# Layer-0 expert loop on the tensor engine: all eight experts in one rolled loop, with the semaphore counts topped up on Pool and Vector

A Trainium2 kernel in raw Bass, reviewed for correctness before it was run.

## The reference

~~~python
import numpy as np
import jax
import jax.numpy as jnp
def _softmax(x, axis=-1):
    return jax.nn.softmax(x, axis=axis)
def _gelu(x):
    return jax.nn.gelu(x, approximate=True)
def _silu(x):
    return jax.nn.silu(x)
def _sigmoid(x):
    return jax.nn.sigmoid(x)
def _layernorm(x, axis=-1, eps=1e-05):
    m = jnp.mean(x, axis=axis, keepdims=True)
    v = jnp.var(x, axis=axis, keepdims=True)
    return (x - m) / jnp.sqrt(v + eps)
def _scatter_add(tgt, idx, src, axis=0):
    return tgt.at[idx].add(src)
def _segment_sum(src, seg, n):
    return jax.ops.segment_sum(src, seg, n)
kernel_name = 'mk_flamingo_gated_d2_seqx_r4_7173f2'
def setup_inputs(seed: int=0):
    np.random.seed(seed)
    _w = jnp.asarray
    def _rec_inputs():
        import jax
        import jax.numpy as jnp
        _rk = jax.random.key(seed)
        x = -0.000125 + 0.9999 * jax.random.normal(jax.random.fold_in(_rk, 1), (16, 128, 256), jnp.float32)
        _lenS = 128 - jax.random.randint(jax.random.fold_in(_rk, 7), (16,), 0, max(1, 128 // 4) + 1, jnp.int32)
        _lenS2 = 128 - jax.random.randint(jax.random.fold_in(_rk, 8), (16,), 0, max(1, 128 // 4) + 1, jnp.int32)
        _ctx_1024P = jax.random.normal(jax.random.fold_in(_rk, 11), (16, 16, 256), jnp.float32)
        _ctx_1024c = jax.random.dirichlet(jax.random.fold_in(_rk, 511), 0.3 * jnp.ones((16,), jnp.float32), (16, 128))
        _ctx_1024t = jnp.einsum('bsk,bkd->bsd', _ctx_1024c, _ctx_1024P)
        _ctx_1024t = _ctx_1024t * jax.lax.rsqrt(jnp.mean(jnp.square(_ctx_1024t)) + 1e-12) * 0.953939
        ctx_1024 = -1.52775e-05 + 0.999936 * (_ctx_1024t + 0.3 * jax.random.normal(jax.random.fold_in(_rk, 611), (16, 128, 256), jnp.float32))
        _validS = jnp.arange(128)[None, :] < _lenS[:, None]
        _validS2 = jnp.arange(128)[None, :] < _lenS2[:, None]
        _causal = jnp.tril(jnp.ones((128, 128), dtype=bool))
        mask_Bx1xS2_bk0 = jnp.logical_not(jnp.broadcast_to(_validS2[:, None, :], (16, 1, 128)))
        _g = jax.random.normal(jax.random.fold_in(_rk, 9001), (2, 2), jnp.float32)
        _g = jnp.sign(_g) * jnp.maximum(jnp.abs(_g), 1.0) + (_g == 0) * 1.0
        g_xattn = _g[0]
        g_ffn = _g[1]
        return (x, ctx_1024, mask_Bx1xS2_bk0, g_xattn, g_ffn)
    x, ctx_1024, mask_Bx1xS2_bk0, g_xattn, g_ffn = _rec_inputs()
    def _L0_xattn_setup():
        import jax, jax.numpy as jnp
        import numpy as np
        DECAY = 0.9
        key = jax.random.key(seed)
        k1, k2, k3 = jax.random.split(key, 3)
        B, S, D = (8, 1024, 256)
        q = jax.random.normal(k1, (B, S, D), dtype=jnp.float32)
        k = jax.random.normal(k2, (B, S, D), dtype=jnp.float32)
        v = jax.random.normal(k3, (B, S, D), dtype=jnp.float32)
        return {'q': q, 'k': k, 'v': v}
    _L0_xattn_all = _L0_xattn_setup()
    _L0_xattn_in = {k: v for k, v in _L0_xattn_all.items() if k in ()}
    del _L0_xattn_all
    def _L0_ffn_setup():
        import math
        import jax, jax.numpy as jnp
        import numpy as np
        B, T, H = (4, 512, 256)
        E, K, F = (8, 2, 512)
        CAP_FACTOR = 1.25
        def _moe_forward(x, Wg, W_in, W_out):
            b, t, h = x.shape
            xf = x.reshape(-1, h)
            S = xf.shape[0]
            C = int(math.ceil(K * S / E * CAP_FACTOR))
            logits = xf @ Wg
            probs = jax.nn.softmax(logits, axis=-1)
            top_vals, top_idx = jax.lax.top_k(probs, K)
            flat_idx = top_idx.T.reshape(-1)
            onehot = jax.nn.one_hot(flat_idx, E, dtype=jnp.int32)
            cum = jnp.cumsum(onehot, axis=0) - 1
            loc = jnp.take_along_axis(cum, flat_idx[:, None], axis=1)[:, 0]
            loc = loc.reshape(K, S).T
            keep = loc < C
            gates = top_vals * keep.astype(top_vals.dtype)
            denom = jnp.maximum(gates.sum(-1, keepdims=True), 1e-09)
            gates = gates / denom
            loc_c = jnp.where(keep, loc, C)
            e_flat = top_idx.reshape(-1)
            l_flat = loc_c.reshape(-1)
            xk = jnp.broadcast_to(xf[:, None, :], (S, K, h)).reshape(-1, h)
            xk = jnp.where(keep.reshape(-1, 1), xk, 0.0)
            buf = jnp.zeros((E, C + 1, h), x.dtype).at[e_flat, l_flat].set(xk)
            inp = buf[:, :C]
            hid = jnp.einsum('ech,ehf->ecf', inp, W_in)
            a, g = jnp.split(hid, 2, axis=-1)
            hid = jax.nn.gelu(a, approximate=False) * g
            out_e = jnp.einsum('ecf,efh->ech', hid, W_out)
            out_pad = jnp.concatenate([out_e, jnp.zeros((E, 1, h), out_e.dtype)], axis=1)
            gathered = out_pad[e_flat, l_flat].reshape(S, K, h)
            y = (gathered * gates[..., None]).sum(axis=1)
            return y.reshape(b, t, h)
        key = jax.random.key(seed)
        k1, k2, k3, k4 = jax.random.split(key, 4)
        x = jax.random.normal(k1, (B, T, H), dtype=jnp.float32)
        Wg = jax.random.normal(k2, (H, E), dtype=jnp.float32) * 0.02
        W_in = jax.random.normal(k3, (E, H, 2 * F), dtype=jnp.float32) * (1.0 / math.sqrt(H))
        W_out = jax.random.normal(k4, (E, F, H), dtype=jnp.float32) * (1.0 / math.sqrt(F))
        return {'x': x, 'Wg': Wg, 'W_in': W_in, 'W_out': W_out}
    _L0_ffn_all = _L0_ffn_setup()
    _L0_ffn_in = {k: v for k, v in _L0_ffn_all.items() if k in ('Wg', 'W_in', 'W_out')}
    del _L0_ffn_all
    def _L1_xattn_setup():
        import jax, jax.numpy as jnp
        import numpy as np
        B, S, E, D = (4, 512, 256, 256)
        NEG_INF = float('-inf')
        key = jax.random.key(seed)
        ks = jax.random.split(key, 10)
        query = jax.random.normal(ks[0], (B, S, E), dtype=jnp.float32)
        key_t = jax.random.normal(ks[1], (B, S, E), dtype=jnp.float32)
        value = jax.random.normal(ks[2], (B, S, E), dtype=jnp.float32)
        sc = 1.0 / np.sqrt(E)
        Wq = jax.random.uniform(ks[3], (D, E), jnp.float32, -sc, sc)
        bq = jax.random.uniform(ks[4], (D,), jnp.float32, -sc, sc)
        Wk = jax.random.uniform(ks[5], (D, E), jnp.float32, -sc, sc)
        bk = jax.random.uniform(ks[6], (D,), jnp.float32, -sc, sc)
        Wv = jax.random.uniform(ks[7], (D, E), jnp.float32, -sc, sc)
        bv = jax.random.uniform(ks[8], (D,), jnp.float32, -sc, sc)
        lengths = jax.random.randint(ks[9], (B, 1, 1), 1, S + 1)
        pos = jnp.arange(S)[None, None, :]
        padding_mask = pos >= lengths
        return {'query': query, 'key': key_t, 'value': value, 'Wq': Wq, 'bq': bq, 'Wk': Wk, 'bk': bk, 'Wv': Wv, 'bv': bv, 'padding_mask': padding_mask, 'look_ahead_mask': 1}
    _L1_xattn_all = _L1_xattn_setup()
    _L1_xattn_in = {k: v for k, v in _L1_xattn_all.items() if k in ('Wq', 'bq', 'Wk', 'bk', 'Wv', 'bv')}
    del _L1_xattn_all
    def _L1_ffn_setup():
        import jax, jax.numpy as jnp
        import numpy as np
        K = 2
        key = jax.random.key(seed)
        k1, k2, k3, k4 = jax.random.split(key, 4)
        B, S, D, E, F = (2, 256, 256, 8, 1024)
        x = jax.random.normal(k1, (B, S, D), dtype=jnp.float32)
        gate_w = jax.random.normal(k2, (E, D), dtype=jnp.float32) * (1.0 / np.sqrt(D))
        w1 = jax.random.normal(k3, (E, D, F), dtype=jnp.float32) * (1.0 / np.sqrt(D))
        w2 = jax.random.normal(k4, (E, F, D), dtype=jnp.float32) * (1.0 / np.sqrt(F))
        return {'x': x, 'gate_w': gate_w, 'w1': w1, 'w2': w2}
    _L1_ffn_all = _L1_ffn_setup()
    _L1_ffn_in = {k: v for k, v in _L1_ffn_all.items() if k in ('gate_w', 'w1', 'w2')}
    del _L1_ffn_all
    return {'x': x, 'ctx_1024': ctx_1024, 'mask_Bx1xS2_bk0': mask_Bx1xS2_bk0, 'g_xattn': g_xattn, 'g_ffn': g_ffn, 'L0_ffn_Wg': _L0_ffn_in['Wg'], 'L0_ffn_W_in': _L0_ffn_in['W_in'], 'L0_ffn_W_out': _L0_ffn_in['W_out'], 'L1_xattn_Wq': _L1_xattn_in['Wq'], 'L1_xattn_bq': _L1_xattn_in['bq'], 'L1_xattn_Wk': _L1_xattn_in['Wk'], 'L1_xattn_bk': _L1_xattn_in['bk'], 'L1_xattn_Wv': _L1_xattn_in['Wv'], 'L1_xattn_bv': _L1_xattn_in['bv'], 'L1_ffn_gate_w': _L1_ffn_in['gate_w'], 'L1_ffn_w1': _L1_ffn_in['w1'], 'L1_ffn_w2': _L1_ffn_in['w2']}
def reference(x, ctx_1024, mask_Bx1xS2_bk0, g_xattn, g_ffn, L0_ffn_Wg, L0_ffn_W_in, L0_ffn_W_out, L1_xattn_Wq, L1_xattn_bq, L1_xattn_Wk, L1_xattn_bk, L1_xattn_Wv, L1_xattn_bv, L1_ffn_gate_w, L1_ffn_w1, L1_ffn_w2):
    import jax
    import jax.numpy as jnp
    def _L0_xattn_ref(q, k, v):
        import jax, jax.numpy as jnp
        import numpy as np
        DECAY = 0.9
        kv = jnp.swapaxes(k * v, 0, 1)
        def step(r, kv_t):
            r = DECAY * r + kv_t
            return (r, r)
        r0 = jnp.zeros(q.shape[:1] + q.shape[2:], dtype=q.dtype)
        _, rs = jax.lax.scan(step, r0, kv)
        return q * jnp.swapaxes(rs, 0, 1)
    def _L0_ffn_ref(x, Wg, W_in, W_out):
        import math
        import jax, jax.numpy as jnp
        import numpy as np
        B, T, H = (4, 512, 256)
        E, K, F = (8, 2, 512)
        CAP_FACTOR = 1.25
        def _moe_forward(x, Wg, W_in, W_out):
            b, t, h = x.shape
            xf = x.reshape(-1, h)
            S = xf.shape[0]
            C = int(math.ceil(K * S / E * CAP_FACTOR))
            logits = xf @ Wg
            probs = jax.nn.softmax(logits, axis=-1)
            top_vals, top_idx = jax.lax.top_k(probs, K)
            flat_idx = top_idx.T.reshape(-1)
            onehot = jax.nn.one_hot(flat_idx, E, dtype=jnp.int32)
            cum = jnp.cumsum(onehot, axis=0) - 1
            loc = jnp.take_along_axis(cum, flat_idx[:, None], axis=1)[:, 0]
            loc = loc.reshape(K, S).T
            keep = loc < C
            gates = top_vals * keep.astype(top_vals.dtype)
            denom = jnp.maximum(gates.sum(-1, keepdims=True), 1e-09)
            gates = gates / denom
            loc_c = jnp.where(keep, loc, C)
            e_flat = top_idx.reshape(-1)
            l_flat = loc_c.reshape(-1)
            xk = jnp.broadcast_to(xf[:, None, :], (S, K, h)).reshape(-1, h)
            xk = jnp.where(keep.reshape(-1, 1), xk, 0.0)
            buf = jnp.zeros((E, C + 1, h), x.dtype).at[e_flat, l_flat].set(xk)
            inp = buf[:, :C]
            hid = jnp.einsum('ech,ehf->ecf', inp, W_in)
            a, g = jnp.split(hid, 2, axis=-1)
            hid = jax.nn.gelu(a, approximate=False) * g
            out_e = jnp.einsum('ecf,efh->ech', hid, W_out)
            out_pad = jnp.concatenate([out_e, jnp.zeros((E, 1, h), out_e.dtype)], axis=1)
            gathered = out_pad[e_flat, l_flat].reshape(S, K, h)
            y = (gathered * gates[..., None]).sum(axis=1)
            return y.reshape(b, t, h)
        return _moe_forward(x, Wg, W_in, W_out)
    def _L1_xattn_ref(query, key, value, Wq, bq, Wk, bk, Wv, bv, padding_mask, look_ahead_mask):
        import jax, jax.numpy as jnp
        import numpy as np
        B, S, E, D = (4, 512, 256, 256)
        NEG_INF = float('-inf')
        q = query @ Wq.T + bq
        k = key @ Wk.T + bk
        v = value @ Wv.T + bv
        scale = jnp.sqrt(jnp.asarray(q.shape[-1], q.dtype))
        qk = jnp.einsum('bqd,bkd->bqk', q, k) / scale
        if padding_mask is not None:
            qk = jnp.where(padding_mask, NEG_INF, qk)
        if look_ahead_mask:
            causal = jnp.where(jnp.tril(jnp.ones((q.shape[1], k.shape[1]), dtype=bool)), jnp.asarray(0.0, qk.dtype), jnp.asarray(NEG_INF, qk.dtype))
            qk = qk + causal
        attn = jax.nn.softmax(qk, axis=-1)
        return jnp.einsum('bqk,bkd->bqd', attn, v)
    def _L1_ffn_ref(x, gate_w, w1, w2):
        import jax, jax.numpy as jnp
        import numpy as np
        K = 2
        D = x.shape[-1]
        xt = x.reshape(-1, D)
        T = xt.shape[0]
        E = gate_w.shape[0]
        logits = jnp.einsum('td,ed->te', xt, gate_w)
        w_topk, sel = jax.lax.top_k(logits, K)
        w_topk = jax.nn.softmax(w_topk.astype(jnp.float32), axis=-1).astype(x.dtype)
        combine = jnp.zeros((T, E), dtype=x.dtype)
        combine = combine.at[jnp.arange(T)[:, None], sel].add(w_topk)
        h = jax.nn.silu(jnp.einsum('td,edf->tef', xt, w1))
        y = jnp.einsum('tef,efd->ted', h, w2)
        out = jnp.einsum('ted,te->td', y, combine)
        return out.reshape(x.shape)
    x = x + jnp.tanh(g_xattn[0]) * _L0_xattn_ref(_layernorm(x, axis=-1), ctx_1024, ctx_1024)
    x = x + jnp.tanh(g_ffn[0]) * _L0_ffn_ref(_layernorm(x, axis=-1), L0_ffn_Wg, L0_ffn_W_in, L0_ffn_W_out)
    x = x + jnp.tanh(g_xattn[1]) * _L1_xattn_ref(_layernorm(x, axis=-1), ctx_1024, ctx_1024, L1_xattn_Wq, L1_xattn_bq, L1_xattn_Wk, L1_xattn_bk, L1_xattn_Wv, L1_xattn_bv, mask_Bx1xS2_bk0, 1)
    x = x + jnp.tanh(g_ffn[1]) * _L1_ffn_ref(_layernorm(x, axis=-1), L1_ffn_gate_w, L1_ffn_w1, L1_ffn_w2)
    return x
_drawn_inputs = setup_inputs
def setup_inputs(seed=0):
    import zlib
    import numpy as np
    out = dict(_drawn_inputs(seed))
    spreads = {'g_ffn': (-1.0, 0.6)}
    factors = {'L1_xattn_Wq': 8.0,
     'L1_xattn_bq': 38.606,
     'L1_xattn_Wk': 8.0,
     'L1_xattn_bk': 64.0,
     'L1_xattn_bv': 8.0}
    for name, (base, spread) in spreads.items():
        noise = np.random.default_rng([zlib.crc32(name.encode()), seed]).standard_normal(out[name].shape)
        drawn = base * np.exp(spread * noise) if base else spread * noise
        out[name] = jnp.asarray(drawn.astype(out[name].dtype))
    for name, factor in factors.items():
        out[name] = (out[name] * factor).astype(out[name].dtype)
    return out
~~~

## The kernel before

This version passed the check below.

Parts that the change does not touch are left out, as marked.

~~~python
import math
from contextlib import ExitStack
import numpy as np
import concourse.bass as bass
from concourse import mybir
ALU = mybir.AluOpType
ACT = mybir.ActivationFunctionType
AX = mybir.AxisListType
F32 = mybir.dt.float32
F32R = mybir.dt.float32r
BF16 = mybir.dt.bfloat16
I32 = mybir.dt.int32
U32 = mybir.dt.uint32
U8 = mybir.dt.uint8
P = 128
NB, S, D = 16, 128, 256
T = NB * S
DC = D // P
E, K = 8, 2
QB = 4
NQ = NB // QB
QN = QB * P
NG = K * NB
F0 = 512
F1 = 1024
CAP = math.ceil(K * T / E * 1.25)
CT = CAP // P
TILES0 = E * CT
PAIRS = (CT + 1) // 2
FULL1 = K * T // P
TILES1 = FULL1 + E - 1
NA = max(TILES0, TILES1 + 1)
HALF = CAP // 2
FB0 = F0 // P
FB1 = F1 // P
PIECES = 4
STEPS0 = 2 * FB0
DG = D + K
LN_EPS = 1e-5
NEG = -1.0e30
WIN = DC * 2 * F0
WOUT0 = F0 // P * D
WOUT1 = F1 // P * D
SCALE = 1.0 / math.sqrt(D)
# ... lines 45 to 50 left out
CF_W = _at
CB = {"before": (0, P), "ones": (P, 2 * P), "group": (2 * P, 2 * P + NG)}
CB_W = 2 * P + NG
MAP_PARTS = 4
MAP_BLOCKS = 3
def constants():
# ... lines 57 to 64 left out
    put("reset", np.tile(np.arange(NG) > 0, E)[None, :])
# ... lines 66 to 75 left out
def build(nc, x, ctxt, mask, g_xattn, g_ffn, wg0, w_in, w_out, wq, bq, wk, bk, wvT, bv, wg1T, w1, w2, cf_d, out):
    with ExitStack() as ctx:
        def sb(name, shape, dt=F32):
            return ctx.enter_context(nc.sbuf_tensor(name, shape, dt))
        def sem(name):
            return ctx.enter_context(nc.semaphore(name))
        xn_rows = [nc.dram_tensor(f"xn_rows{layer}", [T, width], F32) for layer, width in ((0, D), (1, DG))]
        y_rows = nc.dram_tensor("y_rows", [K * T + NA * P, D], F32)
# ... lines 84 to 99 left out
        xg = sb("xg", [P, 2 * CT, D])
        ys = sb("ys", [P, 2 * CT, D])
        mask8 = sb("mask8", [P, NB * S], U8)
        wqkv = sb("wqkv", [P, 3, DC, D])
# ... lines 104 to 156 left out
        def psum(name):
            return ctx.enter_context(nc.psum_tensor(name, [P, 2, 512], F32))
        PA, PB, PC, PD = psum("PA"), psum("PB"), psum("PC"), psum("PD")
# ... lines 160 to 165 left out
        def tiles_of(pair):
            return range(2 * pair, min(2 * pair + 2, CT))
        def bank0(pair):
            return PB[:, pair % 2, 0:len(tiles_of(pair)) * D].rearrange("p (t c n) -> p t c n", c=DC, n=P)
# ... lines 170 to 175 left out
        def place(n, q):
            return n + (q if n == 3 else 0)
        def xn3(q):
            return 0 if q == NQ - 2 else 1
        def yk(q, k):
            return ((ys[:, 0:QB, :], ys[:, QB:2 * QB, :]),
                    (xg[:, 2 * CT - QB:2 * CT, :], ring[:, 0:QB * D].rearrange("p (b d) -> p b d", b=QB)))[q % 2][k]
        cf_in, cb_ready, g_in, small_in, mask_in = (sem(n) for n in (
            "cf_in", "cb_ready", "g_in", "small_in", "mask_in"))
# ... lines 185 to 204 left out
        win_hi, win_lo, wout_hi, wout_lo = [[sem(f"{n}{layer}") for layer in (0, 1)] for n in (
            "win_hi", "win_lo", "wout_hi", "wout_lo")]
        g0_in = [sem(f"g0_in{s}") for s in range(2 * CT)]
        s0_out = [sem(f"s0_out{s}") for s in range(2 * CT)]
        xt0_done, xt0_hi, xt0_lo, hid0_done, gelu_done, hid0_used, h0_hi, h0_lo = (sem(n) for n in (
            "xt0_done", "xt0_hi", "xt0_lo", "hid0_done", "gelu_done", "hid0_used", "h0_hi", "h0_lo"))
        y0_done, y0_evac, ys0_free = sem("y0_done"), sem("y0_evac"), sem("ys0_free")
        y_in = [sem(f"y_in{q}") for q in range(NQ)]
# ... lines 213 to 232 left out
        for q in range(NQ):
            for n in ("cT again", "bias", "v") if q == 0 else ("cT again", "v", "bias"):
                EV1[n, q] = len(EV1) + 1
        def early(t):
            return [t - 3] if 3 <= t < NQ else []
        def late(t):
            return {NQ: [NQ - 3, NQ - 2], NQ + 1: [NQ - 1]}.get(t, [])
# ... lines 240 to 244 left out
        VAR, COEF, XN = {}, {}, {}
# ... lines 246 to 259 left out
        TAB_EXPERT, TAB_SPLIT, TAB_LANDED, TAB_NUMBER = range(4)
# ... lines 261 to 275 left out
        def _(sp):
# ... lines 277 to 294 left out
            def load(layer, wanted, first):
                src, n = ((w_in_v, w_out_v), (w1_v, w2_v))[layer][1 - first], (DC, (FB0, FB1)[layer])[1 - first]
                dst = raw[:, 0:WIN] if first else raw[:, WIN:WIN + (WOUT0, WOUT1)[layer]]
                sp.dma_start(dst.rearrange("p (c f) -> p c f", c=n), src[wanted])\
                    .then_inc((win_in if first else wout_in)[layer], 16)
            load(0, 0, False)
            sp.wait_ge(zero_ready, 1)
# ... lines 302 to 306 left out
            sp.wait_ge(ret_done, NQ)
            load(0, 0, True)
            sp.wait_ge(xt0_done, PAIRS)
            for e in range(1, E):
                for hi, lo, first in ((win_hi[0], win_lo[0], True), (wout_hi[0], wout_lo[0], False)):
                    sp.wait_ge(hi, 2 * e)
                    sp.wait_ge(lo, 2 * e)
                    load(0, e, first)
            def fetch(q):
                for k in range(K):
                    sp.dma_start(yk(q, k), tiles(y_rows, k * T + q * QN, QB)).then_inc(y_in[q], 16)
            for hi, lo, first in ((win_hi[0], win_lo[0], True), (wout_hi[0], wout_lo[0], False)):
                sp.wait_ge(hi, 2 * E)
                sp.wait_ge(lo, 2 * E)
                load(1, 0, first)
            for s in range(2 * CT):
                sp.wait_ge(s0_out[s], 16 * E // 2)
            for q in range(NQ):
# ... lines 325 to 336 left out
            sp.wait_ge(tab_ready, 1)
            with sp.Fori(0, TILES1) as j:
                changes = sp.value_load(tabi[0:1, TAB_LANDED, bass.ds(j, 1)], min_val=0, max_val=16 * (E + 1))
                with sp.If(changes > 0):
                    e = sp.value_load(tabi[0:1, TAB_EXPERT, bass.ds(j, 1)], min_val=0, max_val=E - 1)
                    need = sp.value_load(tabi[0:1, TAB_SPLIT, bass.ds(j, 1)], min_val=1,
                                         max_val=PIECES * (TILES1 + 1))
                    for hi, lo, first in ((win_hi[1], win_lo[1], True), (wout_hi[1], wout_lo[1], False)):
                        sp.wait_ge(hi, need)
                        sp.wait_ge(lo, need)
                        load(1, e, first)
        @block.gpsimd
        def _(pool):
# ... lines 350 to 355 left out
                                   ALU.mult).then_inc(sq_ready, 1)
                if t == 0:
                    pool.wait_ge(cf_in, 16)
                    pool.wait_ge(small_in, 16 * 8)
                    for n, wide in enumerate((bq_wide, bk_wide)):
                        for k in range(DC):
                            ins = pool.tensor_tensor(wide[:, k, :], c("ones"),
                                                     bqk[:, n, k:k + 1].broadcast_to([P, P]), ALU.mult)
                    ins.then_inc(wide_ready, 1)
            def gather0(e, behind=None):
                for t in range(CT):
                    s = (e % 2) * CT + t
                    if behind is not None:
                        pool.wait_ge(hid0_done, behind * STEPS0 + t + 2)
                    pool.indirect_dma_start(xg[:, s, :], None, xn_rows[0].ap(), bass.IndirectOffsetOnAxis(
                        ap=row_x[:, e * CT + t:e * CT + t + 1], axis=0)).then_inc(g0_in[s], 16)
            def scatter0(e):
                for t in range(CT):
                    s = (e % 2) * CT + t
                    pool.wait_ge(y0_evac, 2 + e * CT + t + 1)
                    pool.indirect_dma_start(y_rows.ap(), bass.IndirectOffsetOnAxis(
                        ap=row_y[:, e * CT + t:e * CT + t + 1], axis=0), ys[:, s, :], None).then_inc(s0_out[s], 16)
                    if e >= 1:
                        pool.wait_ge(s0_out[s - CT if s >= CT else s + CT], 16 * ((e + 1) // 2))
                        pool.sem_inc(ys0_free, 1)
            def value_bias(q):
                pool.wait_ge(evac_done, EV1["v", q])
                v = vv[:, q * QB:(q + 1) * QB, :]
                pool.tensor_tensor(v, v, bvb[:, :].unsqueeze(1).broadcast_to([P, QB, D]), ALU.add)\
                    .then_inc(v_ready, 1)
            pool.wait_ge(rows_ready, 1)
            for n in range(2):
                pool.wait_ge(xn_out0[n], 16 * NQ // 2)
            pool.wait_ge(zero_out, 16 * K * NQ)
            gather0(0)
            gather0(1)
            value_bias(0)
            pool.wait_ge(target0_ready, 1)
            for e in range(E):
                if e + 2 < E:
                    pool.wait_ge(xt0_done, (e + 1) * PAIRS)
                    gather0(e + 2, behind=e)
                scatter0(e)
            def share(q):
                pool.wait_ge(y_in[q], 32)
                n = q * QB + QB - 1
                rows = [yk(q, k)[:, QB - 1, :] for k in range(K)]
                for k in range(K):
                    ins = pool.tensor_tensor(rows[k], rows[k], gates[:, k * NB + n:k * NB + n + 1]
                                             .broadcast_to([P, D]), ALU.mult)
                for k in range(K):
                    ins.then_inc(pool_chain, 1)
                    pool.wait_ge(pool_chain, q * K + k + 1)
                    ins = pool.tensor_tensor(xs[:, n, :], xs[:, n, :], rows[k], ALU.add)
                ins.then_inc(share_done, 1)
            pool.wait_ge(gates_ready, 1)
            value_bias(1)
            for q in range(NQ):
                share(q)
                if q + 2 < NQ:
                    value_bias(q + 2)
            def gather1(j):
                pool.indirect_dma_start(xg1[j % 2], None, xn_rows[1].ap(), bass.IndirectOffsetOnAxis(
                    ap=row_x[:, j:j + 1], axis=0)).then_inc(g1_in[j % 2], 16)
            pool.wait_ge(rows_ready, 2)
            for n, parts in ((0, 1), (1, NQ - 1)):
                pool.wait_ge(xn_out1[n], 16 * parts)
            pool.wait_ge(gate_out, 32)
            gather1(0)
            gather1(1)
            def gate1(j):
                pool.wait_ge(g1_in[j % 2], 16 * (j // 2 + 1))
                at = slot_gate[:, j:j + 1]
                pool.tensor_tensor(at, xg1[j % 2][:, D + 1:D + 2], second[:, j:j + 1], ALU.mult)                    .then_inc(pool_chain, 1)
                pool.wait_ge(pool_chain, NQ * K + j + 1)
                pool.tensor_tensor(at, at, xg1[j % 2][:, D:D + 1], ALU.add).then_inc(slot_gate_ready, 1)
                pool.wait_ge(slot_gate_ready, j + 1)
            def scatter1(j):
                pool.wait_ge(y1_evac, 2 + j + 1)
                pool.indirect_dma_start(out, bass.IndirectOffsetOnAxis(ap=row_o[:, j:j + 1], axis=0),
                                        ys[:, j % 2, :], None, compute_op=ALU.add).then_inc(s1_out[j % 2], 16)
            def free1(j):
                pool.wait_ge(s1_out[j % 2], 16 * (j // 2 + 1))
                pool.sem_inc(ys1_free, 1)
            def ahead1(j):
# ... lines 441 to 456 left out
            for j in range(FULL1, TILES1):
                with pool.If(needed > j):
                    ahead1(j)
                    scatter1(j)
                    free1(j)
        @block.scalar
        def _(act):
# ... lines 464 to 470 left out
            def normalise(n, q, dst):
                act.wait_ge(coef_ready, COEF[n, q])
                for b in range(QB):
                    ins = act.activation(dst[:, b, :], xs[:, q * QB + b, :], ACT.Identity,
                                         scale=rstd[:, place(n, q), b:b + 1], bias=nmr[:, place(n, q), b:b + 1])
                ins.then_inc(xn_ready if n else xn0_ready, 1)
            def keys_out(q):
                act.wait_ge(evac_ready, EV1["gT", q])
# ... lines 479 to 528 left out
            def wout0(e, k):
                act.wait_ge(wout_in[0], e * 16 + 16)
                act.activation(whi[:, wout_half(k)], raw[:, wout_half(k)], ACT.Copy).then_inc(wout_hi[0], 1)
            def xt0(e, pair):
                act.wait_ge(xt0_done, e * PAIRS + pair + 1)
                act.activation(pair_at(xhi, pair), bank0(pair), ACT.Copy).then_inc(xt0_hi, 1)
            def hid0(e, first=False):
# ... lines 536 to 546 left out
            def evac0(par, e, tiles_now):
                for t in tiles_now:
                    act.wait_ge(y0_done, e * CT + t + 1)
                    act.wait_ge(ys0_free, e * CT + t + 1)
                    act.activation(ys[:, par * CT + t, :], PD[:, (par * CT + t) % 2, 0:D], ACT.Copy)\
                        .then_inc(y0_evac, 1)
            def out0(par, e):
                evac0(par, e, [0])
                win0(e + 1, 0)
                xt0(e + 1, 0)
                xt0(e + 1, 1)
                evac0(par, e, [1])
                win0(e + 1, 1)
                evac0(par, e, [2])
                xt0(e + 1, 2)
                evac0(par, e, range(3, CT))
            context_out("cT again", 0)
            for k in range(DC):
# ... lines 565 to 574 left out
            act.sem_inc(y0_evac, 2)
            for pair in range(PAIRS):
                xt0(0, pair)
            hid0(0, first=True)
            out0(0, 0)
            with act.Fori(0, E // 2 - 1) as i:
                for par in (1, 0):
                    e = i * 2 + 2 - par
                    hid0(e)
                    out0(par, e)
            hid0(E - 1)
            evac0(1, E - 1, range(CT))
            def split1(arrived, count, done, pieces):
                act.wait_ge(arrived, count)
# ... lines 589 to 601 left out
            def last_norm(q):
                if q >= 1:
                    act.wait_ge(xn_out1[1], 16 if q < NQ - 1 else 16 * (NQ - 2))
                normalise(3, q, xn[:, xn3(q)])
            for t in range(NQ + 2):
# ... lines 607 to 632 left out
                for q in early(t + 1):
                    root(3, q)
                for q in (early(t) + late(t))[0:1] if t <= NQ else (NQ - 2, NQ - 1):
                    rows_turned("xT3", q)
            def gate_exp(part, first, last):
# ... lines 638 to 647 left out
            def win1(j, count):
                with act.If(count > 0):
                    act.wait_ge(hid1_done, j * 2 + 1)
                    split1(win_in[1], count, win_hi[1], piece_in)
                with act.Else():
                    act.drain().then_inc(win_hi[1], PIECES)
            def wout1(j, count):
                with act.If(count > 0):
                    act.wait_ge(y1_done, j + 1)
                    split1(wout_in[1], count, wout_hi[1], piece_out)
                with act.Else():
                    act.drain().then_inc(wout_hi[1], PIECES)
            def xt1(par, j):
# ... lines 661 to 666 left out
            def turn1(j):
                for n in range(2):
                    act.wait_ge(ht1_done, j * 2 + n + 1)
                    act.activation(hhi[:, n * 512:(n + 1) * 512], PC[:, n, :], ACT.Copy).then_inc(ht1_hi, 1)
            def step(par, j, more=2):
                of_j = landed(j)
                of_next = landed(j + 2) if more == 2 else None
                turn1(j)
                wout1(j, of_j)
                if more >= 1:
                    silu1(j + 1)
                if more >= 2:
                    win1(j + 2, of_next)
                    xt1(par, j + 2)
# ... lines 681 to 687 left out
            win1(1, landed(1))
            with act.Fori(0, FULL1 // 2) as i:
                for par in range(2):
                    step(par, i * 2 + par)
            for j in range(FULL1, TILES1):
                with act.If(needed > j):
                    step(j % 2, j, more=min(2, TILES1 - 1 - j))
        @block.vector
        def _(dve):
# ... lines 697 to 781 left out
            def pick(base=None):
                at = flat(loc[:, :, :])
                if base is None:
                    link(dve.tensor_tensor(at, rank, flat(oh[:, :, :]), ALU.mult))
                else:
                    link(dve.tensor_tensor(loc[:, :, :], rank.rearrange("p (e g) -> p e g", e=E),
                                           base.unsqueeze(2).broadcast_to([P, E, NG]), ALU.add))
                    link(dve.tensor_tensor(at, at, flat(oh[:, :, :]), ALU.mult))
                with nc.allow_low_precision(reason="whole numbers below 2**24"):
                    link(dve.tensor_reduce(smi[:, 0, :], loc[:, :, :].rearrange("p e g -> p g e"), AX.X, ALU.add))
                link(dve.tensor_scalar(smi[:, 1, :], smi[:, 0, :], P - 1, None, ALU.bitwise_and))
# ... lines 793 to 818 left out
            link(dve.tensor_scalar(sm[:, 1, :], smi[:, 0, :], float(CAP), float(64), ALU.is_ge, ALU.mult))
            link(dve.scalar_tensor_tensor(sm[:, 2, :], eidx[:, :], float(CT), smi[:, 2, :], ALU.mult, ALU.add))
            link(dve.tensor_tensor(sm[:, 3, :], sm[:, 1, :], sm[:, 2, :], ALU.add))
            maps(0, sm[:, 3, :])
# ... lines 823 to 861 left out
            def wout0(e, k):
                dve.wait_ge(wout_hi[0], e * 2 + k + 1)
                at = wout_half(k)
                dve.tensor_tensor(wlo[:, at], raw[:, at], whi[:, at].bitcast(F32), ALU.subtract)\
                    .then_inc(wout_lo[0], 1)
            def xt0(e, pair):
                dve.wait_ge(xt0_hi, e * PAIRS + pair + 1)
                dve.tensor_tensor(pair_at(xlo, pair), bank0(pair), pair_at(xhi, pair).bitcast(F32), ALU.subtract)\
                    .then_inc(xt0_lo, 1)
            def hid0(e, first=False):
                for s in range(STEPS0 + 1):
                    if s < STEPS0:
                        dve.wait_ge(gelu_done, e * STEPS0 + s + 1)
                        dve.tensor_tensor(ga[:, s % 4, :], ga[:, s % 4, :], (PA, PC)[s % 2][:, 1, 0:HALF],
                                          ALU.mult).then_inc(hid0_used, 1)
                    if s >= 1:
                        dve.wait_ge(h0_hi, e * STEPS0 + s)
                        dve.tensor_tensor(hid_at(hlo, s - 1), ga[:, (s - 1) % 4, :],
                                          hid_at(hhi, s - 1).bitcast(F32), ALU.subtract).then_inc(h0_lo, 1)
                    if s in (2, 4) and not first:
                        wout0(e, s // 2 - 1)
            def out0(e):
                win0(e + 1, 0)
                xt0(e + 1, 0)
                xt0(e + 1, 1)
                win0(e + 1, 1)
                xt0(e + 1, 2)
            dve.sem_inc(hid0_used, 2)
            dve.sem_inc(h0_lo, 4)
            dve.sem_inc(ys0_free, 2 * CT)
            for k in range(DC):
                win0(0, k)
            for k in range(2):
                wout0(0, k)
            for pair in range(PAIRS):
                xt0(0, pair)
            hid0(0, first=True)
            gates0()
            dve.wait_ge(mask_in, 16)
            pad(0)
            out0(0)
            with dve.Fori(0, E - 2) as i:
                hid0(i + 1)
                out0(i + 1)
            hid0(E - 1)
            def low(dst, src, hi):
                return dve.tensor_tensor(dst, src, hi.bitcast(F32), ALU.subtract)
            def split1(before_it, hi_done, done, pieces):
                for n in range(PIECES):
                    dve.wait_ge(hi_done, before_it + n + 1)
                    low(wlo[:, pieces(n)], raw[:, pieces(n)], whi[:, pieces(n)]).then_inc(done, 1)
            def combine(q):
                dve.wait_ge(y_in[q], 32)
                for k in range(K):
                    for b in range(QB - 1):
                        n = q * QB + b
                        ins = dve.scalar_tensor_tensor(xs[:, n, :], yk(q, k)[:, b, :],
                                                       gates[:, k * NB + n:k * NB + n + 1], xs[:, n, :],
                                                       ALU.mult, ALU.add)
                    link(ins)
                dve.wait_ge(share_done, q + 1)
            split1(0, win_hi[1], win_lo[1], piece_in)
            for t in range(NQ + 2):
                if t == NQ + 1:
                    choose(1, 0)
                if t < NQ:
                    combine(t)
                    dve.sem_inc(yk_used, 1)
                if t < NQ:
                    norm_stats(2, t)
                for q in early(t):
                    coefs(3, q)
                if t < NQ:
                    coefs(2, t)
                if 0 <= t - 1 < NQ:
                    q = t - 1
                    dve.wait_ge(sc_done, q + 1)
                    link(dve.tensor_reduce(att[:, q % 2, 0, :], scores_at(q).rearrange("p (b s) -> p b s", b=QB), AX.X,
                                           ALU.max))
                    link(dve.tensor_scalar(att[:, q % 2, 1, :], att[:, q % 2, 0, :], -SCALE, None, ALU.mult))
                    dve.sem_inc(sc_ready, 1)
                if 0 <= t - 2 < NQ:
                    q = t - 2
                    dve.wait_ge(exp_done, q + 1)
                    link(dve.reciprocal(att[:, q % 2, 3, :], att[:, q % 2, 2, :]))
                    link(dve.tensor_scalar(att[:, q % 2, 3, :], att[:, q % 2, 3, :], tg[:, 1:2], None, ALU.mult))
                    dve.wait_ge(pv_done, q + 1)
# ... lines 949 to 1006 left out
            def win1(j, new):
                with dve.If(new > 0):
                    split1(j * PIECES + PIECES, win_hi[1], win_lo[1], piece_in)
                with dve.Else():
                    dve.drain().then_inc(win_lo[1], PIECES)
            def wout1(j, new):
                with dve.If(new > 0):
                    split1(j * PIECES + PIECES, wout_hi[1], wout_lo[1], piece_out)
                with dve.Else():
                    dve.drain().then_inc(wout_lo[1], PIECES)
            def xt1(par, j):
                dve.wait_ge(xt1_hi, j + 1)
                low(xlo[:, par, 0:D], PB[:, par, 0:D], xhi[:, par, 0:D]).then_inc(xt1_lo, 1)
            def evac1(par, j):
# ... lines 1021 to 1023 left out
                dve.tensor_scalar(ys[:, par, :], PD[:, par, 0:D], slot_gate[:, bass.ds(j, 1)], None, ALU.mult)\
                    .then_inc(y1_evac, 1)
            def step(par, j, more=True, last=True):
                of_j = landed(j)
                of_next = landed(j + 2) if more else None
                if last:
                    evac1(1 - par, j - 1)
# ... lines 1031 to 1034 left out
                wout1(j, of_j)
                if more:
                    win1(j + 2, of_next)
                    xt1(par, j + 2)
# ... lines 1039 to 1045 left out
            step(0, 0, last=False)
            with dve.Fori(0, FULL1 // 2 - 1) as i:
                for par in (1, 0):
                    step(par, i * 2 + 2 - par)
            step(1, FULL1 - 1)
            evac1(1, FULL1 - 1)
            for j in range(FULL1, TILES1):
                with dve.If(needed > j):
                    step(j % 2, j, more=j + 2 < TILES1, last=False)
                    evac1(j % 2, j)
        @block.tensor
        def _(pe):
# ... lines 1058 to 1075 left out
            def retention(q):
# ... lines 1077 to 1079 left out
                for n in range(2):
                    mm = pe.matmul(PA[:, n, :], decay, flat(cx2[:, q % 2, 2 * n:2 * n + 2, :]), start=True, stop=True)
                mm.then_inc(ret_done, 1)
            def weights():
# ... lines 1084 to 1097 left out
            def context(n, q):
                pe.wait_ge(ctx_in[q], 16)
                if n == "cT" and q >= 1:
                    pe.wait_ge(evac_done, EV1["xT", q - 3] if q >= 3 else EV1["cT", q - 1])
                elif n == "cT again":
                    pe.wait_ge(evac_done, EV1[n, q - 1] if q >= 1 else EV1[n, q] - 1)
                turn(cx[:, q * QB:(q + 1) * QB, :]).then_inc(evac_ready, 1)
            def keys(q):
# ... lines 1106 to 1127 left out
            for t in range(NQ + 2):
# ... lines 1129 to 1133 left out
                if t >= 2:
                    q = t - 2
                    pe.wait_ge(xn_ready, XN[1, q])
                    if t < NQ:
                        pe.wait_ge(evac_done, EV1["cT", t])
                    else:
                        pe.wait_ge(evac_done, EV1["xT", q - 1])
                    turn(xn[:, q % 2]).then_inc(evac_ready, 1)
# ... lines 1142 to 1146 left out
            def ranks(layer):
                pe.wait_ge(oh_ready, layer + 1)
                pe.matmul(PD[:, 1, 0:E * NG], before, flat(oh[:, :, :]), start=True, stop=False)
                pe.wait_ge(cum_ready, layer + 1)
                pe.matmul(PD[:, 0, 256:256 + E], ones_b, cum[:, :, NG - 1], start=True, stop=True)\
                    .then_inc(totals_done, 1)
                pe.matmul(PD[:, 1, 0:E * NG], ones_b, flat(cum[:, :, :]), start=False, stop=True).then_inc(rank_done, 1)
            def invert(layer):
                for ready in (part_ready, group_ready):
# ... lines 1156 to 1167 left out
            values(0)
            def exact(dst, lhs_hi, lhs_lo, rhs_hi, rhs_lo, first=True, last=True):
                n = len(lhs_hi)
                for k in range(n):
                    for a, b in ((lhs_hi, rhs_hi), (lhs_hi, rhs_lo), (lhs_lo, rhs_hi)):
                        mm = pe.matmul(dst, a[k], b[k], start=(first and k == 0 and a is lhs_hi and b is rhs_hi),
                                       stop=(last and k == n - 1 and a is lhs_lo))
                return mm
            def xt0(i, par, e, pair):
                if pair == 2:
                    pe.wait_ge(xt0_lo, e * PAIRS + 1)
                for t in tiles_of(pair):
                    s = par * CT + t
                    pe.wait_ge(g0_in[s], i * 16 + 16)
                    for k in range(DC):
                        mm = pe.transpose(bank0(pair)[:, t % 2, k, :], xg[:, s, k * P:(k + 1) * P], ident)
                mm.then_inc(xt0_done, 1)
            def hid0(e, width):
                for s in range(STEPS0):
                    half, fb = divmod(s, FB0)
                    pe.wait_ge(xt0_lo, e * PAIRS + PAIRS - 1 + half)
                    pe.wait_ge(hid0_used, e * STEPS0 + s + 1)
                    for n in range(2):
                        col = n * F0 + fb * P
                        for k in range(DC):
                            if s == 0 and n == 0:
                                pe.wait_ge(win_lo[0], e * DC + k + 1)
                            mm = exact((PA, PC)[s % 2][:, n, 0:width],
                                       *([w[:, col + k * 2 * F0:col + k * 2 * F0 + P]] for w in (whi, wlo)),
                                       *([v[:, k, half * width:(half + 1) * width]] for v in (xhi, xlo)),
                                       first=k == 0, last=k == DC - 1)
                    mm.then_inc(hid0_done, 1)
            def out0(par, e, width, tiles_now):
                for t in tiles_now:
                    pe.wait_ge(wout_lo[0], e * 2 + 2)
                    steps = FB0 if (t + 1) * P <= width else STEPS0
                    pe.wait_ge(h0_lo, e * STEPS0 + steps + 4)
                    pe.wait_ge(y0_evac, e * CT + t + 1)
                    bank = PD[:, (par * CT + t) % 2, 0:D]
                    if t * P < 2 * width:
                        at = t * P + (HALF - width) * (t * P // width)
                        exact(bank, *([h[:, f * CAP + at:f * CAP + at + P] for f in range(FB0)] for h in (hhi, hlo)),
                              *([w[:, WIN + f * D:WIN + (f + 1) * D] for f in range(FB0)] for w in (whi, wlo)))\
                            .then_inc(y0_done, 1)
                    else:
                        pe.matmul(bank, hhi[:, 0:P], whi[:, WIN:WIN + D], start=True, stop=True).then_inc(y0_done, 1)
            def expert0(i, par, e, more=True):
                def run(width):
                    hid0(e, width)
                    out0(par, e, width, [0])
                    if more:
                        xt0(i + par, 1 - par, e + 1, 0)
                        xt0(i + par, 1 - par, e + 1, 1)
                    out0(par, e, width, [1, 2])
                    if more:
                        xt0(i + par, 1 - par, e + 1, 2)
                    out0(par, e, width, range(3, CT))
                with pe.If(pe.value_load(full[0:1, bass.ds(e, 1)], min_val=0, max_val=1) > 0):
                    run(HALF)
                with pe.Else():
                    run((CAP - P) // 2)
            pe.wait_ge(evac_done, EV1["v", 0])
            for pair in range(PAIRS):
                xt0(0, 0, 0, pair)
            with pe.Fori(0, E // 2 - 1) as i:
                for par in range(2):
                    expert0(i, par, i * 2 + par)
            for par in range(2):
                expert0(E // 2 - 1, par, E - 2 + par, more=par == 0)
            pe.wait_ge(hid0_used, E * STEPS0 + 2)
            for q in range(1, NQ):
                context("cT again", q)
                values(q)
                biases(q)
            def last_turn(q):
                pe.wait_ge(xn_ready, XN[3, q])
                turn(xn[:, xn3(q)]).then_inc(evac2_ready, 1)
            def last_router(q):
                pe.wait_ge(evac2_done, EV2["xT3", q])
                router(1, q)
            for t in range(NQ + 2):
                if t <= NQ:
                    for q in early(t - 1):
                        last_router(q)
                if t < NQ:
                    pe.wait_ge(xn_ready, XN[2, t])
                    turn(xn[:, 0]).then_inc(evac2_ready, 1)
                if 0 <= t - 1 < NQ:
                    q = t - 1
                    pe.wait_ge(exp_done, q + 1)
                    if q >= 1:
                        pe.wait_ge(evac2_done, EV2["pT", q - 1])
                    for b in range(QB):
                        mm = pe.transpose(PA[:, 1, b * S:(b + 1) * S], prb[:, b, :], ident)
                    mm.then_inc(evac2_ready, 1)
                if t < NQ:
                    pe.wait_ge(evac2_done, EV2["xT2", t])
                    if t == 0:
                        pe.wait_ge(evac_done, EV1["bias", 3])
                    pe.wait_ge(pad_ready, t + 1)
                    if t >= 2:
                        pe.wait_ge(exp_done, t - 1)
                    for b in range(QB):
                        n = (t * QB + b) * S
                        mm = product(scores_at(t)[:, b * S:(b + 1) * S],
                                     [xT[:, k, b * P:(b + 1) * P] for k in range(DC)] + [ident],
                                     [gT[:, k, n:n + S] for k in range(DC)] + [bias_at[:, n:n + S]])
                    mm.then_inc(sc_done, 1)
                for q in early(t):
                    last_turn(q)
                if 0 <= t - 1 < NQ:
# ... lines 1279 to 1283 left out
                    for b in range(QB):
                        mm = pe.matmul(PC[:, b // 2, (b % 2) * D:(b % 2 + 1) * D], pT[:, b, :], vv[:, q * QB + b, :],
                                       start=True, stop=True)
                    mm.then_inc(pv_done, 1)
                for q in late(t):
# ... lines 1289 to 1331 left out
            needed = number(pe)
            with pe.Fori(0, FULL1 // 2) as i:
                for par in range(2):
                    j = i * 2 + par
# ... lines 1336 to 1339 left out
            for j in range(FULL1, TILES1):
                with pe.If(needed > j):
                    turn1(j)
                    if j + 1 < TILES1:
# ... lines 1344 to 1349 left out
def kernel(**inputs):
    import concourse.bacc as bacc
    from concourse.bass_utils import run_bass_kernel_spmd
    nc = bacc.Bacc("TRN2", target_bir_lowering=False, num_devices=1)
    arrays, args = {}, []
    def give(name, a):
        a = np.ascontiguousarray(a)
        arrays[name] = a
        args.append(nc.dram_tensor(name, a.shape, mybir.dt.from_np(a.dtype), kind="ExternalInput").ap())
    for name in ("x", "ctx_1024", "mask_Bx1xS2_bk0", "g_xattn", "g_ffn", "L0_ffn_Wg", "L0_ffn_W_in", "L0_ffn_W_out"):
        give(name, inputs[name])
    for m in "qkv":
        w = np.asarray(inputs[f"L1_xattn_W{m}"])
        give(f"w{m}", w.T if m == "v" else w)
        b = np.asarray(inputs[f"L1_xattn_b{m}"])
        give(f"b{m}", b if m == "v" else b.reshape(DC, P).T)
    give("gate_wT", np.asarray(inputs["L1_ffn_gate_w"]).T)
    give("w1", inputs["L1_ffn_w1"])
    give("w2", inputs["L1_ffn_w2"])
    give("tables", constants())
    out = nc.dram_tensor("out", (T + P, D), F32, kind="ExternalOutput").ap()
# ... lines 1371 to 1374 left out
~~~

## The change

The tensor engine ran six experts in a loop and wrote the last two out, because the last expert has no successor whose rows need transposing. The change runs all eight experts in one loop, which shortens the instruction stream, and lets the last expert transpose rows for a ninth expert that nobody reads. Pool adds 16 to five gather semaphores and Vector adds `PAIRS` to `xt0_lo`, so that the waits of those extra transposes are met.

~~~diff
--- before.py
+++ after.py
@@ -394,8 +394,11 @@
             for e in range(E):
                 if e + 2 < E:
                     pool.wait_ge(xt0_done, (e + 1) * PAIRS)
                     gather0(e + 2, behind=e)
+                else:
+                    for t in range(CT if e == E - 1 else 0):
+                        pool.sem_inc(g0_in[t], 16)
                 scatter0(e)
             def share(q):
                 pool.wait_ge(y_in[q], 32)
                 n = q * QB + QB - 1
@@ -902,8 +905,9 @@
             out0(0)
             with dve.Fori(0, E - 2) as i:
                 hid0(i + 1)
                 out0(i + 1)
+            dve.sem_inc(xt0_lo, PAIRS)
             hid0(E - 1)
             def low(dst, src, hi):
                 return dve.tensor_tensor(dst, src, hi.bitcast(F32), ALU.subtract)
             def split1(before_it, hi_done, done, pieces):
@@ -1210,31 +1214,27 @@
                               *([w[:, WIN + f * D:WIN + (f + 1) * D] for f in range(FB0)] for w in (whi, wlo)))\
                             .then_inc(y0_done, 1)
                     else:
                         pe.matmul(bank, hhi[:, 0:P], whi[:, WIN:WIN + D], start=True, stop=True).then_inc(y0_done, 1)
-            def expert0(i, par, e, more=True):
+            def expert0(i, par, e):
                 def run(width):
                     hid0(e, width)
                     out0(par, e, width, [0])
-                    if more:
-                        xt0(i + par, 1 - par, e + 1, 0)
-                        xt0(i + par, 1 - par, e + 1, 1)
+                    xt0(i + par, 1 - par, e + 1, 0)
+                    xt0(i + par, 1 - par, e + 1, 1)
                     out0(par, e, width, [1, 2])
-                    if more:
-                        xt0(i + par, 1 - par, e + 1, 2)
+                    xt0(i + par, 1 - par, e + 1, 2)
                     out0(par, e, width, range(3, CT))
                 with pe.If(pe.value_load(full[0:1, bass.ds(e, 1)], min_val=0, max_val=1) > 0):
                     run(HALF)
                 with pe.Else():
                     run((CAP - P) // 2)
             pe.wait_ge(evac_done, EV1["v", 0])
             for pair in range(PAIRS):
                 xt0(0, 0, 0, pair)
-            with pe.Fori(0, E // 2 - 1) as i:
+            with pe.Fori(0, E // 2) as i:
                 for par in range(2):
                     expert0(i, par, i * 2 + par)
-            for par in range(2):
-                expert0(E // 2 - 1, par, E - 2 + par, more=par == 0)
             pe.wait_ge(hid0_used, E * STEPS0 + 2)
             for q in range(1, NQ):
                 context("cT again", q)
                 values(q)
~~~

## The check

The check is the build for the chip, then a run in the instruction-level simulator with its race detector on. The run must end, and the outputs must be finite and agree with the reference within bounds. The ways it can end:

A. it passes
B. a data race: two accesses to the same memory (SBUF, PSUM or DRAM) that nothing orders, a PSUM bank conflict among them
C. a semaphore race: a wait that different increments can meet, or an increment or clear that is not ordered with a wait and can change what the wait sees
D. deadlock or hang: instructions wait on each other for ever, whether the build finds the cycle, the simulator stops, or the run times out
E. NaN or inf turns up in an output or on the way
F. wrong values: finite, but they differ from the reference by more than the check allows
G. a read of memory that was never written or still holds another tile's data, or an access out of bounds
H. the build refuses the kernel: no space, an operand or instruction that the hardware rules do not allow, or a check of the builder such as low-precision accumulation
I. the chip stops the program with an error

## The review, before the run

Sizes: CAP = 640, CT = 5, PAIRS = 3, STEPS0 = 8, E = 8. The new work is `xt0(4, 0, 8, pair)`, issued while expert 7 is current.

**Gather counts (safe).** The extra transposes wait for `g0_in[s]` at 4*16+16 = 80, for s = 0..4. Gathers of experts 0, 2, 4 and 6 give 64, and `pool.sem_inc(g0_in[t], 16)` is meant to give 80. Pool reaches that increment after `scatter0(6)`, which waits for `y0_evac` up to 37. Those evacuations follow PE matmuls issued after PE waited for 64, so the increment cannot replace a gather. It also precedes `scatter0(7)`, so Pool is not stuck behind PE.

**Liveness (safe).** PE's pair-2 transposes wait for `xt0_lo` at 8*3+1 = 25. Vector supplies 3 + 3 + 6*3 = 24, and the top-up makes 27. It is issued before Vector's `hid0(E - 1)`, so nothing waits on a later instruction. The three surplus `xt0_done` increments (25 to 27) meet no wait in the code shown.

**Buffers (safe).** The extra transposes read xg slots 0..4, still holding expert 6's rows. SP's `fetch` writes slots 6..9, and only after all `s0_out` waits. These imply expert 7's last `out0`, which PE issues after the transposes. PB bank 0 was last read by Vector's `xt0(7, 2)`. PE overwrites it after `hid0(7)`, whose `hid0_used` waits cover later Vector instructions. Neither Scalar nor Vector reads PB for expert 8. Later PE work follows in PE order.

**Loop indices and values (safe).** `full` is indexed to 7, and waits with symbolic `e` extend linearly. Branch widths are unchanged, and the discarded transposes reach no output.

**`dve.sem_inc(xt0_lo, PAIRS)` (least trust).** The same semaphore carries real completions: `pair_at(xhi, pair).bitcast(F32), ALU.subtract)` with `.then_inc(xt0_lo, 1)`. Vector's last trip ends with `xt0(7, 0)`, `xt0(7, 1)`, `win0(7, 1)`, `xt0(7, 2)`, and the bare increment follows. The Trainium skill's PSUM page says semaphore operations run on the sequencer, which waits for earlier engine instructions to be dispatched, not completed. The +3 can therefore land before the completions of `xt0(7, 1)` and `xt0(7, 2)`.

PE's `hid0(7)` waits for 7*3+2+half: 23 for the first half and 24 for the second. The intended path to 23 is 21 from earlier experts plus `xt0(7, 0)` and `xt0(7, 1)`. With the top-up, 22 + 3 = 25 meets it while `xt0(7, 1)` is still writing xlo.

Vector does wait between these instructions, on `xt0_hi` at 24. That chain goes back through PE's pair-2 wait of 22, so it proves only `xt0(7, 0)` complete. PE's first matmul additionally waits for `win_lo[0]` at 15, produced before `xt0(7, 1)`. Nothing else orders that completion for the first matmul.

At 24, 23 + 3 = 26 also suffices. The data there are covered because PE has passed `hid0_used` at 60, but the wait can still be met by different increments.

The rest of the kernel avoids this form. `dve.sem_inc(sc_ready, 1)` and `yk_used` follow `link` or a wait. The initial credits precede any counted completion. The branches that must add to a semaphore fed by completions use `dve.drain().then_inc(win_lo[1], PIECES)`. Here there is neither a drain nor a wait for 24.

In simulated time the real increments probably land first, so values would likely agree. A race detector that separates sequencer operations from engine completions should still object. If it treats the increment as ordered after the subtraction, it does not object to this increment.

Chances: A 27%, B 8%, C 58%, D 2%, E 1%, F 1%, G 1%, H 1%, I 1%.

Forecast: C

## The result

The version failed with a semaphore race.

~~~text
SemaphoreRace: PE (I-6663) waits for semaphore $182 xt0_lo >= 23, which can be met by DVE (I-2977) (incremented it to 23) and also by DVE (I-2988) (incremented it to 27): on hardware the wait may pass after either.
~~~

## The repair

A later version passed the same check. Against the failing version:

~~~diff
--- before.py
+++ after.py
@@ -362,19 +362,19 @@
                             ins = pool.tensor_tensor(wide[:, k, :], c("ones"),
                                                      bqk[:, n, k:k + 1].broadcast_to([P, P]), ALU.mult)
                     ins.then_inc(wide_ready, 1)
             def gather0(e, behind=None):
                 for t in range(CT):
                     s = (e % 2) * CT + t
                     if behind is not None:
                         pool.wait_ge(hid0_done, behind * STEPS0 + t + 2)
                     pool.indirect_dma_start(xg[:, s, :], None, xn_rows[0].ap(), bass.IndirectOffsetOnAxis(
-                        ap=row_x[:, e * CT + t:e * CT + t + 1], axis=0)).then_inc(g0_in[s], 16)
+                        ap=row_x[:, e % E * CT + t:e % E * CT + t + 1], axis=0)).then_inc(g0_in[s], 16)
             def scatter0(e):
                 for t in range(CT):
                     s = (e % 2) * CT + t
                     pool.wait_ge(y0_evac, 2 + e * CT + t + 1)
                     pool.indirect_dma_start(y_rows.ap(), bass.IndirectOffsetOnAxis(
                         ap=row_y[:, e * CT + t:e * CT + t + 1], axis=0), ys[:, s, :], None).then_inc(s0_out[s], 16)
                     if e >= 1:
                         pool.wait_ge(s0_out[s - CT if s >= CT else s + CT], 16 * ((e + 1) // 2))
                         pool.sem_inc(ys0_free, 1)
@@ -386,24 +386,21 @@
             pool.wait_ge(rows_ready, 1)
             for n in range(2):
                 pool.wait_ge(xn_out0[n], 16 * NQ // 2)
             pool.wait_ge(zero_out, 16 * K * NQ)
             gather0(0)
             gather0(1)
             value_bias(0)
             pool.wait_ge(target0_ready, 1)
             for e in range(E):
-                if e + 2 < E:
+                if e + 2 <= E:
                     pool.wait_ge(xt0_done, (e + 1) * PAIRS)
                     gather0(e + 2, behind=e)
-                else:
-                    for t in range(CT if e == E - 1 else 0):
-                        pool.sem_inc(g0_in[t], 16)
                 scatter0(e)
             def share(q):
                 pool.wait_ge(y_in[q], 32)
                 n = q * QB + QB - 1
                 rows = [yk(q, k)[:, QB - 1, :] for k in range(K)]
                 for k in range(K):
                     ins = pool.tensor_tensor(rows[k], rows[k], gates[:, k * NB + n:k * NB + n + 1]
                                              .broadcast_to([P, D]), ALU.mult)
                 for k in range(K):
@@ -900,20 +897,20 @@
                 xt0(0, pair)
             hid0(0, first=True)
             gates0()
             dve.wait_ge(mask_in, 16)
             pad(0)
             out0(0)
             with dve.Fori(0, E - 2) as i:
                 hid0(i + 1)
                 out0(i + 1)
+            hid0(E - 1)
             dve.sem_inc(xt0_lo, PAIRS)
-            hid0(E - 1)
             def low(dst, src, hi):
                 return dve.tensor_tensor(dst, src, hi.bitcast(F32), ALU.subtract)
             def split1(before_it, hi_done, done, pieces):
                 for n in range(PIECES):
                     dve.wait_ge(hi_done, before_it + n + 1)
                     low(wlo[:, pieces(n)], raw[:, pieces(n)], whi[:, pieces(n)]).then_inc(done, 1)
             def combine(q):
                 dve.wait_ge(y_in[q], 32)
                 for k in range(K):
~~~

## Which parts matter

Each of these was run through the same check:

- only the part of the repair at lines 371 to 371 (from `ap=row_x[:, e * CT + t:e * CT + t + 1], axis=0)).then_inc(g0_in[s], 16`) of the failing version: failed with a semaphore race, as before
- only the part of the repair at lines 395 to 400 (from `if e + 2 < E:`) of the failing version: was refused by the build ("IndexError: slice (Some(40), Some(41), None) for dimension 1 is out of range [0, 40] for [128, 40] /   line 1368, in kernel: build(nc, *args, out) /   line 348, in build: @block.gpsimd")
- the repair without its part at lines 371 to 371 (from `ap=row_x[:, e * CT + t:e * CT + t + 1], axis=0)).then_inc(g0_in[s], 16`) of the failing version: was refused by the build ("IndexError: slice (Some(40), Some(41), None) for dimension 1 is out of range [0, 40] for [128, 40] /   line 1368, in kernel: build(nc, *args, out) /   line 348, in build: @block.gpsimd")
- the repair without its part at lines 909 to 910 (from `dve.sem_inc(xt0_lo, PAIRS)`) of the failing version: failed with a semaphore race, as before

## Why

**The fault.** `dve.sem_inc(xt0_lo, PAIRS)` stands directly before Vector's `hid0(E - 1)`. It raises a semaphore that completed subtractions also raise, through `.then_inc(xt0_lo, 1)` in Vector's `xt0`. PE counts on that semaphore to know that the low halves in `xlo` are written.

**The arithmetic.** PAIRS is 3. Experts 0 to 6 bring `xt0_lo` to 21, and the three `xt0` calls for expert 7 bring it to 22, 23 and 24. The bare increment then takes it to 27.

In `hid0` PE waits for `e * PAIRS + PAIRS - 1 + half`. For e = 7 that is 23 for the first half and 24 for the second. The message names the wait for 23.

By count, the increment to 23 belongs to the subtraction of pair 1 of expert 7. The only step that ends on 27 is the +3.

**Why the two are not ordered.** The Trainium skill's page "PSUM — Partial Sum Buffer" says a sequencer's semaphore operation follows only the dispatch of earlier engine instructions, not their completion.

Vector's last wait before the +3 is on `xt0_hi` at 24, inside `xt0(7, 2)`. That chain runs back through PE's pair-2 wait, `pe.wait_ge(xt0_lo, e * PAIRS + 1)`, which is 22. It therefore proves that pair 0 is complete, but not pair 1. Starting from 22, the +3 gives 25 and satisfies 23 by itself.

**What removes it.** The repair puts `dve.sem_inc(xt0_lo, PAIRS)` after `hid0(E - 1)`. Vector's `hid0(7)` waits for `gelu_done` at 57 to 64 and then reads products that PE writes in `hid0(7)`. PE passes the wait for 23 before it writes any of them, and the wait for 24 before it writes those of the second half.

So the +3 now comes after both waits. The only later wait on this semaphore in the code shown is 25, for pair 2 of the ninth expert. Twenty-four real increments cannot meet 25, so only the +3 can.

This is a cure, because it adds a real order. It does not block progress: PE needs the 25 only after its own `hid0(7)`, and nothing shown in Vector's `hid0(7)` needs PE beyond that point. Scalar's `hid0` body is left out, so its link in the chain is inferred from the semaphore names and from the passing run.

**What the runs of parts decide.** The repair without the move fails with the semaphore race as before, so this repair needs the move. The Pool edits without it do not help.

The Pool edits replace the +16 on `g0_in` by a real `gather0(8, behind=6)`. The `e % E` in the row index keeps that gather inside the 40 columns. The new condition without `e % E` is refused by the build with the slice 40 to 41 out of range, so those two edits belong together.

**What is not settled.** The move alone was not run. From the code it should be enough to remove the race on `xt0_lo`. The wait for 80 on `g0_in[s]` is reached only by Pool's +16, which follows the `y0_evac` wait of 37 in `scatter0(6)`, after PE's waits for 64. The evidence does not show whether the checker would have objected to that +16 once the first race was gone.

## On a chip

It could do harm: the Trainium skill's PSUM page says sequencer increments do not wait for engine completion, so PE could pass 23 and, on the branch of width `HALF` = 320, whose first half reaches into pair 1, read part of `xlo` for pair 1 before it is written. The result would be finite values with an outdated low part. How wide the window is on a chip, and whether it is ever hit, is not run.

## The review in hindsight

The review forecast C and named the right line, the right wait and the right numbers.

The deciding step was to follow Vector's last wait backwards: "That chain goes back through PE's pair-2 wait of 22, so it proves only `xt0(7, 0)` complete." From there, 22 + 3 = 25 meets 23, which matches the message.

One step goes too far: "but the wait can still be met by different increments", said of the wait for 24. By the review's own argument PE has already passed `hid0_used` at 60. That needs step 1 of Vector's `hid0(7)`, which comes after both the last subtraction and the bare increment. Both have therefore landed by then, and no choice between them remains. The message names only 23.

The review left 27% on a pass, on the thought that a checker might treat the increment as following the subtraction. The result shows that it does not.

## What to carry to other kernels

When a bare semaphore increment is added to satisfy extra waits, list every earlier wait on that semaphore and check for each that the increment lands either after the wait has passed or after all the increments that the wait counts. Program order on the issuing engine is not enough, since a sequencer increment does not wait for the completion of earlier engine instructions. Check that the top-up stands after a drain or a wait that proves the genuine increments complete, or after a wait that proves every consumer has gone past its last genuine count, as the move behind `hid0(E - 1)` arranged here, and that the later place does not hold up the wait it is meant to meet.
